# A change to a kernel

A Trainium2 kernel in raw Bass. Each change is traced through the code before it is run; then its result is given, and at the end why.

## The inputs

The reference program's inputs, by name, type and shape:

~~~text
x: float32 [8, 128, 256]
fside_S2_0: float32 [128]
ctx_2048: float32 [8, 128, 256]
g_xattn: float32 [2]
g_ffn: float32 [2]
L0_xattn_k: float32 [16, 256]
L0_ffn_router_w: float32 [256, 8]
L0_ffn_gate_w: float32 [8, 256, 256]
L0_ffn_up_w: float32 [8, 256, 256]
L0_ffn_down_w: float32 [8, 256, 256]
L0_ffn_shared_gate_w: float32 [256, 256]
L0_ffn_shared_up_w: float32 [256, 256]
L0_ffn_shared_down_w: float32 [256, 256]
L1_xattn_ssm_kernel: float32 [16, 256]
L1_xattn_D: float32 [16]
L1_ffn_gate_w: float32 [64, 256]
L1_ffn_gu_w: float32 [64, 128, 256]
L1_ffn_dp_w: float32 [64, 256, 64]
L1_ffn_sh_gate_w: float32 [64, 256]
L1_ffn_sh_up_w: float32 [64, 256]
L1_ffn_sh_down_w: float32 [256, 64]
L1_ffn_sh_gate1_w: float32 [1, 256]
~~~

## The kernel

This version passes the check below. Parts that the changes do not touch are left out, as marked.

~~~python
from contextlib import ExitStack
import concourse.bass as bass
from concourse import mybir
P = 128
B, C, L = 8, 128, 256
LT = L // P
HEAD = 8
H = C // HEAD
PAIRS = HEAD * HEAD
PAD = P - 1
KP = 384
E0, F0 = 8, 256
BLOCKS = B * C // P + E0 - 1
SLOTS = BLOCKS * P
E1, I1 = 64, 64
NP1 = E1 // 2
R1 = E1 + 1
GROUP = 4
TOK = B * C
NT = TOK // 512
WCOLS = LT * 2 * P + L
WPARTS = (slice(0, LT * 2 * P), slice(LT * 2 * P, WCOLS))
EPS = 1e-5
# ... lines 24 to 29 left out
AX = mybir.AxisListType
K_ID, K_LESS, K_HEAD = 0, P, 2 * P
# ... lines 32 to 35 left out
K_COLS = K_BLOCK + E0 * BLOCKS
# ... lines 37 to 49 left out
def gated_layers(nc, x, ctx_in, gates, skip, kp0, kp1, d1, rw0, gu0, dn0, sgu0, sdn0, rw1, w1, ws1, cst,
                 out):
    st = ExitStack()
    with st:
        def sb(name, shape, dt=F32):
            return st.enter_context(nc.sbuf_tensor(name, shape, dt))
        def sem(name):
            return st.enter_context(nc.semaphore(name))
        ffn0 = ExitStack()
        def sb0(name, shape, dt=F32):
            return ffn0.enter_context(nc.sbuf_tensor(name, shape, dt))
        kp1d = nc.dram_tensor("kp1d", [H, KP], F32, kind="Internal").ap()
        xsort = nc.dram_tensor("xsort", [SLOTS, L], F32, kind="Internal").ap()
        ysort = nc.dram_tensor("ysort", [SLOTS, L], F32, kind="Internal").ap()
        wtok = nc.dram_tensor("wtok", [R1, TOK], F32, kind="Internal").ap()
        X = sb("X", [P, B, L])
        CN = sb("CN", [P, B, L])
        CR = sb("CR", [P, B, LT, P])
        XN = sb("XN", [P, B, L])
        XS = sb("XS", [P, B, L])
        CT = sb("CT", [P, LT * B, C])
        CRT = sb("CRT", [P, LT * B, C])
        VT = sb("VT", [P, LT * B, C])
# ... lines 73 to 76 left out
        K = sb("K", [P, K_COLS])
        lessb = sb("lessb", [P, P], BF16)
        onesb = sb("onesb", [P, P], BF16)
        skipc = sb("skipc", [P, 1])
        hskip = sb("hskip", [P, P])
        gt = sb("gt", [P, 4])
        gin = sb("gin", [P, 4])
        kpt = sb("kpt", [H, KP])
        dt1 = sb("dt1", [H, 1])
        neghalf = sb("neghalf", [P, B])
# ... lines 87 to 92 stand in the diff
        WR = sb("WR", [P, 2, WCOLS])
        RW0 = sb0("RW0", [P, LT, E0])
        GU0 = sb0("GU0", [P, E0, LT, 2 * F0])
# ... lines 96 to 102 stand in the diff
        pick = sb0("pick", [P, B])
        oh = sb0("oh", [P, B, E0], BF16)
# ... lines 105 to 110 stand in the diff
        blke = sb0("blke", [1, BLOCKS, E0])
        blkf = sb0("blkf", [1, BLOCKS])
# ... lines 113 to 116 left out
        zero = sb0("zero", [P, L])
        XB = sb0("XB", [P, 2, L])
        XBT = sb0("XBT", [P, 2, LT, P])
        SG = sb0("SG", [P, 2, F0])
        HB = sb0("HB", [P, 2, F0])
        HBT = sb0("HBT", [P, 2, F0 // P, P])
        YB = sb0("YB", [P, 2, L])
        ffn0.close()
        XH = sb("XH", [P, LT * B, C], F32R)
        XL = sb("XL", [P, LT * B, C], F32R)
        WSH = sb("WSH", [P, LT * P + L], F32R)
        WSL = sb("WSL", [P, LT * P + L], F32R)
        WH = sb("WH", [P, 2, WCOLS], F32R)
# ... lines 130 to 135 stand in the diff
        HI = sb("HI", [P, NT, 512], F32R)
        LO = sb("LO", [P, NT, 512], F32R)
# ... lines 138 to 144 left out
        rden = sb("rden", [P, B])
        W1 = sb("W1", [P, B, R1])
# ... lines 147 to 153 stand in the diff
        s_const = sem("constants_made")
        s_d1 = sem("d_added")
        s_dve = sem("vector_steps")
        s_gates = sem("gates_ready")
        s_var = [sem(f"variance{n}") for n in range(4)]
        s_rstd = [sem(f"rstd{n}") for n in range(4)]
        s_xn = [sem(f"normed{n}") for n in range(4)]
        s_rev = sem("ctx_reversed")
# ... lines 162 to 167 stand in the diff
        s_conv = [sem(f"conv{a}") for a in range(2)]
        s_z = [sem(f"times_query{a}") for a in range(2)]
# ... lines 170 to 176 left out
        s_pos = sem("positions")
# ... lines 178 to 181 left out
        s_shsi = sem("shared_silu")
        s_shh = sem("shared_hidden")
        s_shdn = sem("shared_down")
        s_shadd = sem("shared_added")
# ... lines 186 to 191 left out
        s_bht = sem("block_hidden_turned")
# ... lines 193 to 196 left out
        s_yg = [sem(f"gathered{b}") for b in range(B)]
        s_raw = [sem(f"in_raw{i}") for i in range(2)]
        s_wb = [sem(f"in_weights_of_tokens{i}") for i in range(2)]
# ... lines 200 to 209 left out
        s_ssi = sem("shared1_silu")
        s_stw = sem("shared1_weighted")
        s_shi = sem("shared1_hi")
        s_slo = sem("shared1_lo")
        s_sdn = sem("shared1_down")
        s_wh = [sem("pair_high_up"), sem("pair_high_down")]
        s_wl = [sem("pair_low_up"), sem("pair_low_down")]
# ... lines 217 to 227 stand in the diff
        x_n = x.rearrange("b c l -> c b l")
        c_n = ctx_in.rearrange("b c l -> c b l")
        out_n = out.rearrange("b c l -> c b l")
        def bank(i, n=512):
            return PS[:, i, 0:n]
# ... lines 233 to 240 left out
        def head_runs(eng, body):
            body(0, True)
            with eng.Fori(1, H // GROUP) as i:
# ... lines 244 to 252 stand in the diff
                             ).then_inc(s_T[a][u], 16)
            for a, kp in ((0, kp0), (1, kp1d)):
                if a:
                    sp.wait_ge(s_in["kp1d"], 16)
# ... lines 257 to 301 left out
            for q in range(4):
                sp.wait_ge(s_end, q + 1)
                sp.dma_start(out_n[:, 2 * q:2 * q + 2, :], X[:, 2 * q:2 * q + 2, :]).then_inc(s_in["out"], 16)
            sp.wait_ge(s_in["out"], 64)
        @block.gpsimd
        def _(pool):
            pool.memset(neghalf[:], -0.5).then_inc(s_const, 1)
# ... lines 309 to 319 stand in the diff
                        h = GROUP * i + u
                        if not first or u >= 2:
                            pool.wait_ge(s_conv[a], h - 1)
                        pool.tensor_tensor(pairs(KV[:, u % 2, :]), over_j(head(left, h)), over_i(head(right, h)),
# ... lines 324 to 330 stand in the diff
            pool.wait_ge(s_in["zero"], 16)
            for b in range(B):
                pool.wait_ge(s_xs, b + 1)
                pool.indirect_dma_start(out=xsort, out_offset=bass.IndirectOffsetOnAxis(ap=sloti[:, b:b + 1], axis=0),
                                        in_=XS[:, b, :], in_offset=None).then_inc(s_scat, 16)
# ... lines 336 to 346 left out
            for b in range(B):
                pool.indirect_dma_start(out=XS[:, b, :], out_offset=None, in_=ysort,
                                        in_offset=bass.IndirectOffsetOnAxis(ap=sloti[:, b:b + 1], axis=0)
                                        ).then_inc(s_yg[b], 16)
# ... lines 351 to 356 stand in the diff
            with pool.Fori(0, NP1 // 2) as i:
                for u in range(2):
                    for part in range(2):
                        pool.wait_ge(s_wh[part], 2 * i + u + 1)
# ... lines 361 to 364 left out
        def _(act):
            act.dma_start(K[:, :], cst).then_inc(s_in["cst"], 16)
            act.dma_start(gin[:, :], gates.partition_broadcast(P)).then_inc(s_in["small"], 16)
# ... lines 368 to 414 stand in the diff
                    act.wait_ge(s_bgu, j - 1)
                act.activation(XBT[:, par, :, :], PS[:, par, 0:L].rearrange("p (k s) -> p k s", k=LT), ACT.Copy
# ... lines 417 to 438 left out
            for j in range(BLOCKS - 3, BLOCKS):
                if j + 1 < BLOCKS:
                    silu_block(j + 1, (j + 1) % 2, False)
                if j + 2 < BLOCKS:
                    turn_block(j + 2, j % 2, False)
# ... lines 444 to 451 stand in the diff
                    act.wait_ge((s_gu, s_dn)[part], 2 * p - 2)
                w = WPARTS[part]
# ... lines 454 to 503 stand in the diff
            def own(ins):
                n_own[0] += 1
# ... lines 506 to 533 stand in the diff
            dve.tensor_tensor(XS[:, :, :], XN[:, :, :], CRf, ALU.mult).then_inc(s_vc, 1)
            dve.wait_ge(s_gates, 1)
# ... lines 536 to 546 left out
            def combine(a, query):
                def body(i, first):
                    for u in range(GROUP):
# ... lines 550 to 555 left out
                        dve.tensor_tensor(pairs(z), pairs(y), over_j(head(query, h)), ALU.mult).then_inc(s_z[a], 1)
                        dve.wait_ge(s_z[a], h + 1)
# ... lines 558 to 577 stand in the diff
            dve.tensor_reduce(mx[:, :], LG[:, :, :], AX.X, ALU.max).then_inc(s_mx, 1)
# ... lines 579 to 593 left out
            settle()
            dve.wait_ge(s_xn[1], B)
# ... lines 596 to 603 stand in the diff
            settle()
            own(dve.tensor_tensor(cmpk[:, :, :], nblk[:].unsqueeze(1).broadcast_to([P, E0, E0]),
# ... lines 606 to 628 left out
            settle()
            dve.tensor_copy(blki[:, :], blkf[:, :]).then_inc(s_slot, 1)
# ... lines 631 to 643 stand in the diff
                if not first:
                    dve.wait_ge(s_bhp, j - 1)
                dve.tensor_tensor(HB[:, u, :], SG[:, u, :], PS[:, 4 + u, F0:2 * F0], ALU.mult).then_inc(s_bh, 1)
# ... lines 647 to 649 left out
                dve.tensor_copy(HBT[:, u, :, :], PS[:, 2 + u, 0:F0].rearrange("p (k s) -> p k s", k=F0 // P)
                                ).then_inc(s_bht, 1)
            for u in range(2):
                hidden(0, u, True)
            with dve.Fori(1, BLOCKS // 2) as i:
# ... lines 655 to 682 stand in the diff
                own(dve.tensor_copy(LG1[:, 4 * n:4 * n + 4, :],
                                    PS[:, 4 + n, 0:4 * R1].rearrange("p (b e) -> p b e", b=4)))
# ... lines 685 to 701 left out
            own(dve.reciprocal(rden[:, :], den[:, :]))
            settle()
# ... lines 704 to 747 stand in the diff
                dve.scalar_tensor_tensor(xq, bank(q), gt[:, 3:4], xq, ALU.mult, ALU.add).then_inc(s_end, 1)
        @block.tensor
        def _(pe):
            def turn(n, src, ready, base, free=None):
                for q in range(4):
                    t, half = q % 2, q // 2
                    ready(half)
                    if free:
                        free(q)
                    for k in range(4):
# ... lines 758 to 769 stand in the diff
            def convolve(a):
                def body(i, first):
# ... lines 772 to 784 left out
            def back(a):
                pe.wait_ge(s_red[a], H)
                for q in range(4):
                    for k in range(4):
# ... lines 789 to 795 stand in the diff
            pe.wait_ge(s_tv[1], 4)
            pe.wait_ge(s_in["rw"], 16)
            for b in range(B):
                for k in range(LT):
                    last = pe.matmul(PS[:, 4, E0 * b:E0 * b + E0], VT[:, k * B + b, :], RW0[:, k, :], start=k == 0,
# ... lines 801 to 804 left out
            def shared_up(n, f):
                for k in range(LT):
                    last = pe.matmul(bank(f), SGU0[:, k, P * f:P * f + P], tokens(k, n), start=k == 0,
# ... lines 808 to 842 stand in the diff
                    pe.wait_ge(s_bxt, j - 1)
                for k in range(LT):
                    last = pe.transpose(PS[:, par, P * k:P * k + P], XB[:, par, P * k:P * k + P], ident)
                last.then_inc(s_bx, 1)
# ... lines 847 to 867 left out
            def down_block(j, par, e, first):
# ... lines 869 to 871 left out
                for k in range(F0 // P):
                    last = pe.matmul(PS[:, 6 + par, 0:L], HBT[:, par, k, :],
                                     DN0[:, bass.ds(e, 1), k, :].rearrange("p o f -> p (o f)"), start=k == 0,
                                     stop=k == F0 // P - 1)
                last.then_inc(s_bdn, 1)
            pe.wait_ge(s_slot, 2)
# ... lines 878 to 884 stand in the diff
                    up_block(j + 1, 1 - u, expert(1 - u), first and u == 0)
                if not isinstance(j, int) or j + 2 < BLOCKS:
# ... lines 887 to 897 left out
            with pe.Fori(1, BLOCKS // 2 - 1) as i:
                for u in range(2):
# ... lines 900 to 905 stand in the diff
            back(1)
            turn(3, lambda b, t: XN[:, b, P * t:P * t + P], lambda half: pe.wait_ge(s_xn[3], 4 * half + 4), 0)
            pe.wait_ge(s_tv[3], 4)
            pe.wait_ge(s_in["rw1"], 16)
# ... lines 910 to 915 left out
            def split_product(dst, high, low, xh, xl, start, stop):
                pe.matmul(dst, high, xh, start=start, stop=False)
                pe.matmul(dst, high, xl, start=False, stop=False)
                return pe.matmul(dst, low, xh, start=False, stop=stop)
            def tok_half(t, k, n):
                return t[:, k * B + 4 * n:k * B + 4 * n + 4, :].rearrange("p b c -> p (b c)")
            pe.wait_ge(s_wsl, 1)
            pe.wait_ge(s_x1, 4)
# ... lines 924 to 938 stand in the diff
                        w = slice(P * (2 * k + g), P * (2 * k + g) + P)
                        last = split_product(bank(2 * n + g), WH[:, u, w], WL[:, u, w], tok_half(XH, k, n),
                                             tok_half(XL, k, n), k == 0, k == LT - 1)
                last.then_inc(s_gu, 1)
            def down(p, u, n, stop=False):
                pe.wait_ge(s_wl[1], p + 1)
                pe.wait_ge(s_lo, 2 * p + n + 1)
                for t in range(LT):
                    w = slice(2 * LT * P + P * t, 2 * LT * P + P * t + P)
                    last = split_product(bank(4 + 2 * t + n), WH[:, u, w], WL[:, u, w], HI[:, n, :], LO[:, n, :],
                                         False, stop)
                last.then_inc(s_dn, 1)
            up(0, 0, 0, True)
            pe.wait_ge(s_w1, 2)
            for b in range(B):
                last = pe.transpose(PS[0:R1, 4 + b // 4, P * (b % 4):P * (b % 4) + P], W1[:, b, :], ident)
# ... lines 955 to 961 stand in the diff
                    w = slice(LT * P + P * t, LT * P + P * t + P)
                    last = split_product(bank(4 + 2 * t + n), WSH[:, w], WSL[:, w], HI[:, n, :], LO[:, n, :],
                                         True, False)
                last.then_inc(s_sdn, 1)
            def pair(p, u):
# ... lines 967 to 980 stand in the diff
                last.then_inc(s_fin, 1)
INS = ["x", "ctx", "gates", "skip", "kp0", "kp1", "d1", "rw0", "gu0", "dn0", "sgu0", "sdn0", "rw1", "w1", "ws1", "cst"]
# ... lines 983 to 1021 left out
~~~

## The check

Each version is built for the chip and then run in the instruction-level simulator with its race detector on. The run must end, and the outputs must be finite and agree with the reference within bounds. A version can fail by a data race, a semaphore race, a deadlock, NaN or inf, wrong values, a read of memory that it has not written, or a refusal by the build. The simulator fills memory that was never written with NaN and refuses most reads of bytes that still belong to an earlier tile.

## Change 1, to the kernel above

~~~diff
--- before.py
+++ after.py
@@ -87,6 +87,8 @@
         stt = sb("stt", [P, B, 6])
         mv = sb("mv", [P, B, 2])
         ve = sb("ve", [P, B])
+        negmean = sb("negmean", [P, B])
+        shift = sb("shift", [P, B])
         rstd = sb("rstd", [P, B])
         RW1 = sb("RW1", [P, LT, R1])
         WS = sb("WS", [P, LT * P + L])
@@ -96,7 +98,7 @@
         DN0 = sb0("DN0", [P, E0, F0 // P, L])
         SGU0 = sb0("SGU0", [P, LT, 2 * F0])
         SDN0 = sb0("SDN0", [P, F0 // P, L])
-        HS = sb0("HS", [P, 2, 512])
+        HS = sb0("HS", [P, NT, 2, 512])
         LG = sb0("LG", [P, B, E0])
         eqm = sb0("eqm", [P, B, E0])
         mx = sb0("mx", [P, B])
@@ -105,6 +107,7 @@
         ex = sb0("ex", [P, B])
         score = sb0("score", [P, B])
         cmpk = sb0("cmpk", [P, E0, E0])
+        cnt = sb0("cnt", [P, E0])
         nblk = sb0("nblk", [P, E0])
         upto = sb0("upto", [P, E0])
         start0 = sb0("start0", [P, E0])
@@ -130,6 +133,8 @@
         WL = sb("WL", [P, 2, WCOLS], F32R)
         WB = sb("WB", [P, 2, TOK])
         WBS = sb("WBS", [I1, TOK])
+        SHS = sb("SHS", [I1, NT, 512])
+        SHU = sb("SHU", [I1, NT, 512])
         SI = sb("SI", [P, NT, 512])
         MU = sb("MU", [P, NT, 512])
         TK = sb("TK", [P, NT, 512])
@@ -147,7 +152,7 @@
         WTS = sb("WTS", [R1, TOK])
         PS = st.enter_context(nc.psum_tensor("PS", [P, 8, 512], F32))
         ident = K[:, K_ID:K_ID + P]
-        s_in = {n: sem("in_" + n) for n in ("x", "ctx", "cst", "small", "kp1", "kp1d", "rw", "sh0", "zero", "rw1", "ws1", "wtok", "wbs",
+        s_in = {n: sem("in_" + n) for n in ("x0", "x1", "ctx0", "ctx1", "cst", "small", "kp1", "kp1d", "rw", "sh0", "zero", "rw1", "ws1", "wtok", "wbs",
                                            "out")}
         s_w0 = [sem(f"in_w0_{e}") for e in range(2)]
         s_T = [[sem(f"in_toeplitz{a}_{u}") for u in range(4)] for a in range(2)]
@@ -162,6 +167,8 @@
         s_tp0 = sem("turned_in_psum0")
         s_tp = [s_tp0] + [sem(f"turned_in_psum{n}") for n in (1, 2, 3)]
         s_tv = [sem(f"turned{n}") for n in range(4)]
+        s_ct = sem("ctx_turned")
+        s_crt = sem("reversed_ctx_turned")
         s_vc = sem("v_times_ctx")
         s_skip = sem("skip_sums")
         s_kv = [sem(f"kv{a}") for a in range(2)]
@@ -217,11 +224,12 @@
         s_gu = sem("pair_gu")
         s_si = sem("pair_silu")
         s_mul = sem("pair_product")
+        s_zero1 = sem("upper_rows_zeroed")
         s_tw = sem("pair_weighted")
         s_hi = sem("pair_hi")
         s_lo = sem("pair_lo")
         s_dn = sem("pair_down")
-        s_acc = sem("sum_out_of_psum")
+        s_acc = [sem(f"sum_out_of_psum{t}") for t in range(LT)]
         s_fin = sem("final_psum")
         s_end = sem("final")
         block = st.enter_context(nc.Block())
@@ -244,9 +252,10 @@
                 body(i, False)
         @block.sync
         def _(sp):
-            for half in range(2):
-                sp.dma_start(X[:, 4 * half:4 * half + 4, :], x_n[:, 4 * half:4 * half + 4, :]).then_inc(s_in["x"], 16)
-            sp.dma_start(CN[:, :, :], c_n).then_inc(s_in["ctx"], 16)
+            for name, dst, src in (("x", X, x_n), ("ctx", CN, c_n)):
+                for half in range(2):
+                    b = slice(4 * half, 4 * half + 4)
+                    sp.dma_start(dst[:, b, :], src[:, b, :]).then_inc(s_in[name + str(half)], 16)
             def toeplitz(a, kp, h, u):
                 rows = bass.AP(tensor=kp.tensor, offset=0, ap=[[KP, H], [1, P], [1, L]])
                 sp.dma_start(TW[:, u:u + 1, :], rows[bass.ds(h, 1), :, :].rearrange("o p l -> p o l")
@@ -309,11 +318,15 @@
             pool.memset(onesb[:], 1.0).then_inc(s_const, 1)
             pool.memset(zero[:], 0.0).then_inc(s_const, 1)
             def rstd_of(n):
-                pool.wait_ge(s_const, 1)
-                pool.wait_ge(s_var[n], 1)
-                if n:
-                    pool.wait_ge(s_rstd[n - 1], 1)
-                pool.tensor_tensor(rstd[:], ve[:], neghalf[:], ALU.pow).then_inc(s_rstd[n], 1)
+                for half in range(2):
+                    b = slice(4 * half, 4 * half + 4)
+                    pool.wait_ge(s_const, 1)
+                    pool.wait_ge(s_var[n], half + 1)
+                    if n:
+                        pool.wait_ge(s_xn[n - 1], B)
+                    pool.tensor_tensor(rstd[:, b], ve[:, b], neghalf[:, b], ALU.pow).then_inc(s_rstd[n], 1)
+                    pool.wait_ge(s_rstd[n], 2 * half + 1)
+                    pool.tensor_tensor(shift[:, b], negmean[:, b], rstd[:, b], ALU.mult).then_inc(s_rstd[n], 1)
             def products(a, left, right):
                 def body(i, first):
                     for u in range(GROUP):
@@ -324,7 +337,8 @@
                                            ALU.mult).then_inc(s_kv[a], 1)
                 head_runs(pool, body)
             rstd_of(0)
-            pool.wait_ge(s_tv[0], 12)
+            pool.wait_ge(s_tv[0], 4)
+            pool.wait_ge(s_crt, 4)
             products(0, VT, CRT)
             rstd_of(1)
             pool.wait_ge(s_slot, 2)
@@ -351,6 +365,8 @@
             rstd_of(2)
             pool.wait_ge(s_conv[0], H)
             products(1, CRT, CRT)
+            pool.memset(HI[:, :, :].bitcast(F32), 0.0).then_inc(s_zero1, 1)
+            pool.memset(LO[:, :, :].bitcast(F32), 0.0).then_inc(s_zero1, 1)
             rstd_of(3)
             pool.wait_ge(s_wsh, 1)
             pool.tensor_tensor(WSL[:, :], WS[:, :], WSH[:, :].bitcast(F32), ALU.subtract).then_inc(s_wsl, 1)
@@ -368,47 +384,52 @@
             act.dma_start(skipc[:, :], skip).then_inc(s_in["small"], 16)
             act.dma_start(kpt[:, :], kp1).then_inc(s_in["kp1"], 16)
             act.dma_start(dt1[:, :], d1).then_inc(s_in["kp1"], 16)
+            def normed(n, dst):
+                for half in range(2):
+                    act.wait_ge(s_rstd[n], 2 * half + 2)
+                    for b in range(4 * half, 4 * half + 4):
+                        act.activation(dst(b), X[:, b, :].rearrange("c (t m) -> c t m", t=LT), ACT.Identity,
+                                       scale=rstd[:, b:b + 1], bias=shift[:, b:b + 1]).then_inc(s_xn[n], 1)
+            def forward(b):
+                return XN[:, b, :].rearrange("c (t m) -> c t m", t=LT)
+            normed(0, lambda b: forward(b)[:, :, ::-1])
+            for half in range(2):
+                act.wait_ge(s_in["ctx" + str(half)], 16)
+                b = slice(4 * half, 4 * half + 4)
+                act.activation(CR[:, b, :, :], CN[:, b, :].rearrange("c b (t m) -> c b t m", t=LT)[:, :, :, ::-1],
+                               ACT.Copy).then_inc(s_rev, 1)
+            def out_of_psum(n, dst, first, base, done):
+                for q in range(4):
+                    act.wait_ge(s_tp[n], first + q + 1)
+                    t, half = q % 2, q // 2
+                    act.activation(dst[:, t * B + 4 * half:t * B + 4 * half + 4, :],
+                                   PS[:, base + q, :].rearrange("p (b c) -> p b c", b=4), ACT.Copy
+                                   ).then_inc(done, 1)
+            out_of_psum(0, CRT, 8, 0, s_crt)
+            act.wait_ge(s_in["cst"], 16)
+            act.activation(lessb[:, :], K[:, K_LESS:K_LESS + P], ACT.Copy).then_inc(s_rev, 1)
+            act.wait_ge(s_in["small"], 32)
+            act.activation(gt[:, :], gin[:, :], ACT.Tanh).then_inc(s_gates, 1)
             act.dma_start(RW0[:, :, :], rw0.rearrange("(k p) e -> p k e", p=P)).then_inc(s_in["rw"], 16)
             act.dma_start(SGU0[:, :, :], sgu0.rearrange("(k p) f -> p k f", p=P)).then_inc(s_in["sh0"], 16)
             act.dma_start(SDN0[:, :, :], sdn0.rearrange("(k p) f -> p k f", p=P)).then_inc(s_in["sh0"], 16)
+            act.wait_ge(s_const, 3)
+            act.dma_start(xsort.rearrange("(j p) l -> p j l", p=P),
+                          zero[:].unsqueeze(1).broadcast_to([P, BLOCKS, L])).then_inc(s_in["zero"], 16)
             for e in range(E0):
                 act.dma_start(GU0[:, e, :, :], gu0[e].rearrange("(k p) f -> p k f", p=P)).then_inc(s_w0[0], 16)
                 act.dma_start(DN0[:, e, :, :], dn0[e].rearrange("(k p) f -> p k f", p=P)).then_inc(s_w0[1], 16)
             act.dma_start(RW1[:, :, :], rw1.rearrange("(k p) e -> p k e", p=P)).then_inc(s_in["rw1"], 16)
             act.dma_start(WS[:, :], ws1).then_inc(s_in["ws1"], 16)
-            act.wait_ge(s_const, 3)
-            act.dma_start(xsort.rearrange("(j p) l -> p j l", p=P),
-                          zero[:].unsqueeze(1).broadcast_to([P, BLOCKS, L])).then_inc(s_in["zero"], 16)
             act.wait_ge(s_d1, 1)
             act.dma_start(kp1d, kpt[:, :]).then_inc(s_in["kp1d"], 16)
-            act.wait_ge(s_in["ctx"], 16)
-            for half in range(2):
-                b = slice(4 * half, 4 * half + 4)
-                act.activation(CR[:, b, :, :], CN[:, b, :].rearrange("c b (t m) -> c b t m", t=LT)[:, :, :, ::-1],
-                               ACT.Copy).then_inc(s_rev, 1)
-            act.wait_ge(s_in["cst"], 16)
-            act.activation(lessb[:, :], K[:, K_LESS:K_LESS + P], ACT.Copy).then_inc(s_rev, 1)
-            act.wait_ge(s_in["small"], 32)
-            act.activation(gt[:, :], gin[:, :], ACT.Tanh).then_inc(s_gates, 1)
-            def out_of_psum(n, dst, first, groups, base):
-                for q in range(groups):
-                    act.wait_ge(s_tp[n], first + q + 1)
-                    t, half = q % 2, q // 2
-                    act.activation(dst[:, t * B + 4 * half:t * B + 4 * half + 4, :],
-                                   PS[:, base + q, :].rearrange("p (b c) -> p b c", b=4), ACT.Copy
-                                   ).then_inc(s_tv[n], 1)
-            out_of_psum(0, CRT, 0, 4, 0)
-            out_of_psum(0, CT, 4, 4, 4)
-            out_of_psum(0, VT, 8, 4, 0)
-            out_of_psum(1, VT, 0, 4, 0)
+            normed(1, forward)
             act.wait_ge(s_mx, 1)
             act.activation(ex[:, :], mx[:, :], ACT.Exp, scale=-1.0).then_inc(s_ex, 1)
             for n in range(2):
                 act.wait_ge(s_shgu, n + 1)
-                if n:
-                    act.wait_ge(s_shdn, n)
                 for f in range(2):
-                    act.activation(HS[:, f, :], bank(f), ACT.Silu).then_inc(s_shsi, 1)
+                    act.activation(HS[:, n, f, :], bank(f), ACT.Silu).then_inc(s_shsi, 1)
             def turn_block(j, par, first):
                 act.wait_ge(s_bx, j + 1)
                 if not first:
@@ -444,8 +465,9 @@
                 act.wait_ge(s_bdn, j + 1)
                 act.wait_ge(s_byo[j % 2], 16 * (j // 2))
                 act.activation(YB[:, j % 2, :], PS[:, 6 + j % 2, 0:L], ACT.Copy).then_inc(s_by, 1)
-            out_of_psum(2, VT, 0, 4, 0)
-            out_of_psum(3, VT, 0, 4, 0)
+            normed(2, forward)
+            normed(3, forward)
+            out_of_psum(3, VT, 0, 0, s_tv[3])
             def high(part, p, u, first):
                 act.wait_ge(s_raw[u], 16 * (p // 2 + 1) if isinstance(p, int) else first)
                 if not isinstance(p, int) or p >= 2:
@@ -454,50 +476,64 @@
                 act.activation(WH[:, u, w], WR[:, u, w], ACT.Copy).then_inc(s_wh[part], 1)
             act.wait_ge(s_in["ws1"], 16)
             act.activation(WSH[:, :], WS[:, :], ACT.Copy).then_inc(s_wsh, 1)
-            for part in range(2):
-                high(part, 0, 0, None)
+            for p in range(2):
+                for part in range(2):
+                    high(part, p, p, None)
             act.wait_ge(s_e1, 1)
             act.activation(ex1[:, :, :], ex1[:, :, :], ACT.Exp).then_inc(s_ee, 1)
             act.activation(exs[:, :], LG1[:, :, E1], ACT.Exp, scale=-1.0).then_inc(s_ee, 1)
             for n in range(NT):
                 act.wait_ge(s_sgu, n + 1)
-                act.activation(SI[0:I1, n, :], PS[0:I1, 2 * n, :], ACT.Silu).then_inc(s_ssi, 1)
-                act.activation(MU[0:I1, n, :], PS[I1:P, 2 * n, :], ACT.Copy).then_inc(s_ssi, 1)
+                act.activation(SHS[:, n, :], PS[0:I1, 6 + n, :], ACT.Silu).then_inc(s_ssi, 1)
+                act.activation(SHU[:, n, :], PS[I1:P, 6 + n, :], ACT.Copy).then_inc(s_ssi, 1)
+            def silu(p, n, first):
+                act.wait_ge(s_gu, 2 * p + n + 1)
+                if not first:
+                    act.wait_ge(s_mul, 2 * p + n - 1)
+                act.activation(SI[:, n, :], bank(2 * n), ACT.Silu).then_inc(s_si, 1)
+            def hidden_high(p, n, first):
+                act.wait_ge(s_tw, 2 * p + n + 1)
+                if first:
+                    act.wait_ge(s_sdn, n + 1)
+                else:
+                    act.wait_ge(s_dn, 2 * p + n - 1)
+                act.activation(HI[:, n, :], TK[:, n, :], ACT.Copy).then_inc(s_hi, 1)
+            silu(0, 0, True)
             for n in range(2):
                 act.wait_ge(s_wt, n + 1)
                 act.activation(WTS[:, 512 * n:512 * n + 512], PS[0:R1, 4 + n, :], ACT.Copy).then_inc(s_wts, 1)
             act.wait_ge(s_wts, 2)
             act.dma_start(wtok, WTS[:, :]).then_inc(s_in["wtok"], 16)
+            silu(0, 1, True)
+            silu(1, 0, False)
+            high(0, 2, 0, None)
+            silu(1, 1, False)
+            act.wait_ge(s_zero1, 1)
             for n in range(NT):
                 act.wait_ge(s_stw, n + 1)
-                act.activation(HI[0:I1, n, :], TK[0:I1, n, :], ACT.Copy).then_inc(s_shi, 1)
-            def pair(p, u, first, more, nxt):
+                act.activation(HI[0:I1, n, :], SHU[:, n, :], ACT.Copy).then_inc(s_shi, 1)
+            for n in range(NT):
+                hidden_high(0, n, True)
+            hidden_high(1, 0, False)
+            high(1, 2, 0, None)
+            hidden_high(1, 1, False)
+            def pair(p, u, more, nxt):
                 for n in range(NT):
-                    act.wait_ge(s_gu, 2 * p + n + 1)
-                    if not first:
-                        act.wait_ge(s_mul, 2 * p + n - 1)
-                    act.activation(SI[:, n, :], bank(2 * n), ACT.Silu).then_inc(s_si, 1)
+                    silu(p, n, False)
                     if n == 0 and more:
                         high(0, p + 1, 1 - u, nxt)
-                    act.wait_ge(s_tw, 2 * p + n + 1)
-                    if first:
-                        act.wait_ge(s_sdn, n + 1)
-                    else:
-                        act.wait_ge(s_dn, 2 * p + n - 1)
-                    act.activation(HI[:, n, :], TK[:, n, :], ACT.Copy).then_inc(s_hi, 1)
+                    hidden_high(p, n, False)
                     if n == 1 and more:
                         high(1, p + 1, 1 - u, nxt)
-            pair(0, 0, True, True, None)
-            pair(1, 1, False, True, None)
             with act.Fori(1, NP1 // 2 - 1) as i:
-                pair(2 * i, 0, False, True, 16 * (i + 1))
-                pair(2 * i + 1, 1, False, True, 16 * (i + 2))
-            pair(NP1 - 2, 0, False, True, None)
-            pair(NP1 - 1, 1, False, False, None)
-            act.wait_ge(s_dn, 2 * NP1)
-            for n in range(NT):
+                pair(2 * i, 0, True, 16 * (i + 1))
+                pair(2 * i + 1, 1, True, 16 * (i + 2))
+            pair(NP1 - 2, 0, True, None)
+            pair(NP1 - 1, 1, False, None)
+            for n in range(NT):
+                act.wait_ge(s_dn, 2 * NP1 - 1 + n)
                 act.activation(OT[:, 4 * n:4 * n + 4, :].rearrange("p b c -> p (b c)"), bank(4 + n), ACT.Copy
-                               ).then_inc(s_acc, 1)
+                               ).then_inc(s_acc[0], 1)
         @block.vector
         def _(dve):
             n_own = [0]
@@ -506,28 +542,35 @@
                 ins.then_inc(s_dve, 1)
             def settle():
                 dve.wait_ge(s_dve, n_own[0])
-            def norm_stats(n, ready=None):
-                for b in range(B):
-                    if ready:
-                        ready(b)
-                    own(dve.bn_stats(stt[:, b, :], X[:, b, :]))
-                settle()
-                for b in range(B):
-                    own(dve.bn_aggr(mv[:, b, :], stt[:, b, :]))
-                settle()
-                dve.tensor_scalar_add(ve[:], mv[:, :, 1], EPS).then_inc(s_var[n], 1)
-                dve.wait_ge(s_rstd[n], 1)
-            def normed(n, b, dst):
-                dve.tensor_scalar(dst, X[:, b, :].rearrange("c (t m) -> c t m", t=LT), mv[:, b, 0:1],
-                                  rstd[:, b:b + 1], ALU.subtract, ALU.mult).then_inc(s_xn[n], 1)
+            def norm_stats(n, before):
+                for half in range(2):
+                    before(half)
+                    for b in range(4 * half, 4 * half + 4):
+                        own(dve.bn_stats(stt[:, b, :], X[:, b, :]))
+                    settle()
+                    for b in range(4 * half, 4 * half + 4):
+                        own(dve.bn_aggr(mv[:, b, :], stt[:, b, :]))
+                    settle()
+                    b = slice(4 * half, 4 * half + 4)
+                    if n:
+                        dve.wait_ge(s_rstd[n - 1], 4)
+                    own(dve.tensor_scalar(negmean[:, b], mv[:, b, 0], -1.0, None, ALU.mult))
+                    dve.tensor_scalar_add(ve[:, b], mv[:, b, 1], EPS).then_inc(s_var[n], 1)
+                    settle()
+            def out_of_psum(n, dst, first, base, done):
+                for q in range(4):
+                    dve.wait_ge(s_tp[n], first + q + 1)
+                    t, half = q % 2, q // 2
+                    dve.tensor_copy(dst[:, t * B + 4 * half:t * B + 4 * half + 4, :],
+                                    PS[:, base + q, :].rearrange("p (b c) -> p b c", b=4)).then_inc(done, 1)
+            norm_stats(0, lambda half: dve.wait_ge(s_in["x" + str(half)], 16))
+            out_of_psum(0, VT, 0, 0, s_tv[0])
+            out_of_psum(0, CT, 4, 4, s_ct)
             dve.wait_ge(s_in["kp1"], 32)
             dve.tensor_tensor(kpt[:, PAD:PAD + 1], kpt[:, PAD:PAD + 1], dt1[:, :], ALU.add).then_inc(s_d1, 1)
-            norm_stats(0, lambda b: dve.wait_ge(s_in["x"], 32) if b == 0 else None)
-            for b in range(B):
-                normed(0, b, XN[:, b, :].rearrange("c (t m) -> c t m", t=LT)[:, :, ::-1])
             dve.wait_ge(s_in["cst"], 16)
             dve.wait_ge(s_in["small"], 32)
-            dve.wait_ge(s_rev, 3)
+            dve.wait_ge(s_rev, 2)
             dve.wait_ge(s_xn[0], B)
             own(dve.tensor_scalar(hskip[:, :], K[:, K_HEAD:K_HEAD + P], skipc[:, 0:1], None, ALU.mult))
             CRf = CR[:, :, :, :].rearrange("c b t m -> c b (t m)")
@@ -558,20 +601,19 @@
                         dve.tensor_reduce(head(OT, h), pairs(z).rearrange("p a i j -> p a j i"), AX.X, ALU.add
                                           ).then_inc(s_red[a], 1)
                 head_runs(dve, body)
-            def add_back(a, g):
-                for q in range(4):
+            def add_back(a, g, half):
+                for q in range(2 * half, 2 * half + 2):
                     dve.wait_ge(s_back[a], q + 1)
                     own(dve.scalar_tensor_tensor(X[:, 2 * q:2 * q + 2, :].rearrange("c b l -> c (b l)"), bank(4 + q),
                                                  g, X[:, 2 * q:2 * q + 2, :].rearrange("c b l -> c (b l)"),
                                                  ALU.mult, ALU.add))
                 settle()
-            dve.wait_ge(s_tv[0], 12)
+            dve.wait_ge(s_ct, 4)
             settle()
             combine(0, CT)
-            add_back(0, gt[:, 0:1])
-            norm_stats(1)
-            for b in range(B):
-                normed(1, b, XN[:, b, :].rearrange("c (t m) -> c t m", t=LT))
+            norm_stats(1, lambda half: add_back(0, gt[:, 0:1], half))
+            dve.wait_ge(s_kv[0], H)
+            out_of_psum(1, VT, 0, 0, s_tv[1])
             dve.wait_ge(s_lg, 1)
             own(dve.tensor_copy(LG[:, :, :], PS[:, 4, 0:B * E0].rearrange("p (b e) -> p b e", b=B)))
             settle()
@@ -596,8 +638,10 @@
             for b in range(B):
                 dve.tensor_scalar(XS[:, b, :], XN[:, b, :], score[:, b:b + 1], None, ALU.mult).then_inc(s_xs, 1)
             dve.wait_ge(s_pos, 1)
-            cnt = PS[:, 5, B * E0:B * E0 + E0]
-            own(dve.tensor_tensor(cmpk[:, :, :], cnt.unsqueeze(2).broadcast_to([P, E0, E0]),
+            own(dve.tensor_reduce(cnt[:, :], PS[:, 5, B * E0:2 * B * E0].rearrange("p (b e) -> p e b", b=B), AX.X,
+                                  ALU.add))
+            settle()
+            own(dve.tensor_tensor(cmpk[:, :, :], cnt[:].unsqueeze(2).broadcast_to([P, E0, E0]),
                                   K[:, K_FULL:K_FULL + E0 * E0].rearrange("p (e k) -> p e k", e=E0), ALU.is_gt))
             settle()
             own(dve.tensor_reduce(nblk[:, :], cmpk[:, :, :], AX.X, ALU.add))
@@ -631,13 +675,7 @@
             for n in range(2):
                 for f in range(2):
                     dve.wait_ge(s_shsi, 2 * n + f + 1)
-                    dve.tensor_tensor(HS[:, f, :], HS[:, f, :], bank(2 + f), ALU.mult).then_inc(s_shh, 1)
-                for q in range(2):
-                    dve.wait_ge(s_shdn, n + 1)
-                    b = slice(4 * n + 2 * q, 4 * n + 2 * q + 2)
-                    dve.scalar_tensor_tensor(X[:, b, :].rearrange("c b l -> c (b l)"), bank(6 + q), gt[:, 1:2],
-                                             X[:, b, :].rearrange("c b l -> c (b l)"), ALU.mult, ALU.add
-                                             ).then_inc(s_shadd, 1)
+                    dve.tensor_tensor(HS[:, n, f, :], HS[:, n, f, :], bank(2 + f), ALU.mult).then_inc(s_shh, 1)
             def hidden(i, u, first, j=None):
                 j = 2 * i + u if j is None else j
                 dve.wait_ge(s_bsi, j + 1)
@@ -655,28 +693,31 @@
                 for u in range(2):
                     hidden(i, u, False)
             hidden(0, (BLOCKS - 1) % 2, False, BLOCKS - 1)
-            def gathered(b):
-                dve.wait_ge(s_yg[b], 16)
-                if b == 0:
-                    dve.wait_ge(s_shadd, 4)
-                own(dve.scalar_tensor_tensor(X[:, b, :], XS[:, b, :], gt[:, 1:2], X[:, b, :], ALU.mult, ALU.add))
+            for q in range(4):
+                dve.wait_ge(s_shdn, q // 2 + 1)
+                b = slice(2 * q, 2 * q + 2)
+                dve.scalar_tensor_tensor(X[:, b, :].rearrange("c b l -> c (b l)"), bank(q), gt[:, 1:2],
+                                         X[:, b, :].rearrange("c b l -> c (b l)"), ALU.mult, ALU.add
+                                         ).then_inc(s_shadd, 1)
+            def gathered(half):
+                dve.wait_ge(s_shadd, 4)
+                for b in range(4 * half, 4 * half + 4):
+                    dve.wait_ge(s_yg[b], 16)
+                    own(dve.scalar_tensor_tensor(X[:, b, :], XS[:, b, :], gt[:, 1:2], X[:, b, :], ALU.mult, ALU.add))
                 settle()
             norm_stats(2, gathered)
-            for b in range(B):
-                normed(2, b, XN[:, b, :].rearrange("c (t m) -> c t m", t=LT))
+            out_of_psum(2, VT, 0, 0, s_tv[2])
             dve.wait_ge(s_tv[2], 4)
             dve.wait_ge(s_red[0], H)
             combine(1, VT)
-            add_back(1, gt[:, 2:3])
-            norm_stats(3)
-            for b in range(B):
-                normed(3, b, XN[:, b, :].rearrange("c (t m) -> c t m", t=LT))
+            norm_stats(3, lambda half: add_back(1, gt[:, 2:3], half))
             for q in range(4):
-                dve.wait_ge(s_tv[3], q + 1)
+                dve.wait_ge(s_tp[3], q + 1)
                 part = slice((q % 2) * B + 4 * (q // 2), (q % 2) * B + 4 * (q // 2) + 4)
-                own(dve.tensor_copy(XH[:, part, :], VT[:, part, :]))
+                turned = PS[:, q, :].rearrange("p (b c) -> p b c", b=4)
+                own(dve.tensor_copy(XH[:, part, :], turned))
                 settle()
-                dve.tensor_tensor(XL[:, part, :], VT[:, part, :], XH[:, part, :].bitcast(F32), ALU.subtract
+                dve.tensor_tensor(XL[:, part, :], turned, XH[:, part, :].bitcast(F32), ALU.subtract
                                   ).then_inc(s_x1, 1)
             for n in range(2):
                 dve.wait_ge(s_lg1, n + 1)
@@ -704,44 +745,55 @@
             dve.tensor_tensor(W1[:, :, 0:E1], keep[:, :, :], rden[:].unsqueeze(2).broadcast_to([P, B, E1]), ALU.mult
                               ).then_inc(s_w1, 1)
             dve.reciprocal(W1[:, :, E1], exs[:, :]).then_inc(s_w1, 1)
-            own(dve.memset(HI[I1:P, :, :].bitcast(F32), 0.0))
-            own(dve.memset(LO[I1:P, :, :].bitcast(F32), 0.0))
-            settle()
-            for n in range(NT):
-                t = slice(512 * n, 512 * n + 512)
+            def product(p, n, first):
+                dve.wait_ge(s_si, 2 * p + n + 1)
+                if not first:
+                    dve.wait_ge(s_tw, 2 * p + n - 1)
+                dve.tensor_tensor(MU[:, n, :], SI[:, n, :], bank(2 * n + 1), ALU.mult).then_inc(s_mul, 1)
+            def weighted(p, u, n, rounds):
+                dve.wait_ge(s_wb[u], 32 * rounds)
+                dve.wait_ge(s_mul, 2 * p + n + 1)
+                dve.tensor_tensor(TK[:, n, :], MU[:, n, :], WB[:, u, 512 * n:512 * n + 512], ALU.mult
+                                  ).then_inc(s_tw, 1)
+            def hidden_low(p, n):
+                dve.wait_ge(s_hi, 2 * p + n + 1)
+                dve.tensor_tensor(LO[:, n, :], TK[:, n, :], HI[:, n, :].bitcast(F32), ALU.subtract
+                                  ).then_inc(s_lo, 1)
+            for n in range(NT):
                 dve.wait_ge(s_ssi, 2 * n + 2)
-                own(dve.tensor_tensor(MU[0:I1, n, :], SI[0:I1, n, :], MU[0:I1, n, :], ALU.mult))
-                settle()
-                dve.wait_ge(s_in["wbs"], 16)
-                dve.tensor_tensor(TK[0:I1, n, :], MU[0:I1, n, :], WBS[:, t], ALU.mult).then_inc(s_stw, 1)
+                own(dve.tensor_tensor(SHU[:, n, :], SHS[:, n, :], SHU[:, n, :], ALU.mult))
+            product(0, 0, True)
+            product(0, 1, True)
+            settle()
+            dve.wait_ge(s_in["wbs"], 16)
+            for n in range(NT):
+                dve.tensor_tensor(SHU[:, n, :], SHU[:, n, :], WBS[:, 512 * n:512 * n + 512], ALU.mult
+                                  ).then_inc(s_stw, 1)
+            dve.wait_ge(s_zero1, 2)
             for n in range(NT):
                 dve.wait_ge(s_shi, n + 1)
-                dve.tensor_tensor(LO[0:I1, n, :], TK[0:I1, n, :], HI[0:I1, n, :].bitcast(F32), ALU.subtract
+                dve.tensor_tensor(LO[0:I1, n, :], SHU[:, n, :], HI[0:I1, n, :].bitcast(F32), ALU.subtract
                                   ).then_inc(s_slo, 1)
+            for n in range(NT):
+                weighted(0, 0, n, 1)
             dve.wait_ge(s_slo, 2)
-            def pair(i, u, first):
-                p = 2 * i + u
-                for n in range(NT):
-                    dve.wait_ge(s_si, 2 * p + n + 1)
-                    if not first or u:
-                        dve.wait_ge(s_tw, 2 * p + n - 1 if not first or u or n else 1)
-                    dve.tensor_tensor(MU[:, n, :], SI[:, n, :], bank(2 * n + 1), ALU.mult).then_inc(s_mul, 1)
-                    dve.wait_ge(s_wb[u], 32 * (i + 1))
-                    dve.wait_ge(s_mul, 2 * p + n + 1)
-                    dve.tensor_tensor(TK[:, n, :], MU[:, n, :], WB[:, u, 512 * n:512 * n + 512], ALU.mult
-                                      ).then_inc(s_tw, 1)
-                    dve.wait_ge(s_hi, 2 * p + n + 1)
-                    dve.tensor_tensor(LO[:, n, :], TK[:, n, :], HI[:, n, :].bitcast(F32), ALU.subtract
-                                      ).then_inc(s_lo, 1)
-            for u in range(2):
-                pair(0, u, True)
+            for n in range(NT):
+                hidden_low(0, n)
+            for n in range(NT):
+                product(1, n, False)
+                dve.wait_ge(s_lo, n + 1)
+                weighted(1, 1, n, 1)
+                hidden_low(1, n)
             with dve.Fori(1, NP1 // 2) as i:
                 for u in range(2):
-                    pair(i, u, False)
-            dve.wait_ge(s_dn, 2 * NP1)
-            for n in range(NT):
+                    for n in range(NT):
+                        product(2 * i + u, n, False)
+                        weighted(2 * i + u, u, n, i + 1)
+                        hidden_low(2 * i + u, n)
+            for n in range(NT):
+                dve.wait_ge(s_dn, 2 * NP1 - 1 + n)
                 dve.tensor_copy(OT[:, B + 4 * n:B + 4 * n + 4, :].rearrange("p b c -> p (b c)"), bank(6 + n)
-                                ).then_inc(s_acc, 1)
+                                ).then_inc(s_acc[1], 1)
             for q in range(4):
                 dve.wait_ge(s_fin, q + 1)
                 xq = X[:, 2 * q:2 * q + 2, :].rearrange("c b l -> c (b l)")
@@ -758,12 +810,12 @@
                         last = pe.transpose(PS[:, base + q, P * k:P * k + P], src(4 * half + k, t), ident)
                     last.then_inc(s_tp[n], 1)
             pe.wait_ge(s_in["cst"], 16)
-            turn(0, lambda b, t: CR[:, b, t, :], lambda half: pe.wait_ge(s_rev, half + 1), 0)
-            turn(0, lambda b, t: CN[:, b, P * t:P * t + P], lambda half: None, 4)
-            turn(0, lambda b, t: XN[:, b, P * t:P * t + P], lambda half: pe.wait_ge(s_xn[0], 4 * half + 4), 0,
+            turn(0, lambda b, t: XN[:, b, P * t:P * t + P], lambda half: pe.wait_ge(s_xn[0], 4 * half + 4), 0)
+            turn(0, lambda b, t: CN[:, b, P * t:P * t + P], lambda half: pe.wait_ge(s_in["ctx" + str(half)], 16), 4)
+            turn(0, lambda b, t: CR[:, b, t, :], lambda half: pe.wait_ge(s_rev, half + 1), 0,
                  lambda q: pe.wait_ge(s_tv[0], q + 1))
             pe.wait_ge(s_vc, 1)
-            pe.wait_ge(s_tv[0], 8)
+            pe.wait_ge(s_ct, 4)
             for q in range(4):
                 pe.matmul(bank(4 + q), hskip[:, :], XS[:, 2 * q:2 * q + 2, :].rearrange("c b l -> c (b l)"),
                           start=True, stop=True).then_inc(s_skip, 1)
@@ -789,7 +841,7 @@
                         b, t = 2 * q + k // 2, k % 2
                         last = pe.transpose(PS[:, 4 + q, P * k:P * k + P], OT[:, t * B + b, :], ident)
                     last.then_inc(s_back[a], 1)
-            pe.wait_ge(s_tv[0], 12)
+            pe.wait_ge(s_crt, 4)
             convolve(0)
             back(0)
             turn(1, lambda b, t: XN[:, b, P * t:P * t + P], lambda half: pe.wait_ge(s_xn[1], 4 * half + 4), 0)
@@ -808,35 +860,29 @@
                                      stop=k == LT - 1)
                 return last
             def shared_down(n):
-                pe.wait_ge(s_shh, 2 * n + 2)
-                if n:
-                    pe.wait_ge(s_shadd, 2)
                 for b in range(4):
                     for k in range(2):
-                        last = pe.matmul(PS[:, 6 + b // 2, L * (b % 2):L * (b % 2) + L], HS[:, k, P * b:P * b + P],
-                                         SDN0[:, k, :], start=k == 0, stop=k == 1)
+                        last = pe.matmul(PS[:, 2 * n + b // 2, L * (b % 2):L * (b % 2) + L],
+                                         HS[:, n, k, P * b:P * b + P], SDN0[:, k, :], start=k == 0, stop=k == 1)
                 last.then_inc(s_shdn, 1)
             pe.wait_ge(s_in["sh0"], 32)
             shared_up(0, 0)
-            shared_up(0, 1)
             pe.wait_ge(s_oh, 1)
+            pe.wait_ge(s_rev, 3)
             pos = PS[:, 5, 0:B * E0]
             pe.matmul(pos, lessb[:, :], oh[:, :, :].rearrange("p b e -> p (b e)"), start=True, stop=True)
             for d in range(1, B):
                 pe.matmul(PS[:, 5, E0 * d:B * E0], onesb[:, :], oh[:, 0:B - d, :].rearrange("p b e -> p (b e)"),
                           start=False, stop=True, skip_group_check=True)
-            for b in range(B):
-                last = pe.matmul(PS[:, 5, B * E0:B * E0 + E0], onesb[:, :], oh[:, b, :], start=False,
-                                 stop=True, skip_group_check=True)
-            last.then_inc(s_pos, 1)
+            pe.matmul(PS[:, 5, B * E0:2 * B * E0], onesb[:, :], oh[:, :, :].rearrange("p b e -> p (b e)"), start=True,
+                      stop=True).then_inc(s_pos, 1)
+            shared_up(0, 1)
             shared_up(0, 2)
             shared_up(0, 3).then_inc(s_shgu, 1)
             pe.wait_ge(s_shh, 2)
             for f in range(3):
                 shared_up(1, f)
             shared_up(1, 3).then_inc(s_shgu, 1)
-            shared_down(0)
-            shared_down(1)
             def turn_block(j, par, first, loads):
                 pe.wait_ge(s_xb[par], 16 * loads)
                 if not first:
@@ -878,7 +924,6 @@
             pe.wait_ge(s_w0[0], 16 * E0)
             pe.wait_ge(s_w0[1], 16 * E0)
             pe.wait_ge(s_shh, 4)
-            pe.wait_ge(s_shadd, 4)
             def step(j, u, first, loads):
                 turn_hidden(j, u, first)
                 if not isinstance(j, int) or j + 1 < BLOCKS:
@@ -900,6 +945,10 @@
                     step(2 * i + u, u, False, i + 2)
             for j in range(BLOCKS - 3, BLOCKS):
                 step(j, j % 2, False, j // 2 + 2)
+            pe.wait_ge(s_bht, BLOCKS)
+            for n in range(2):
+                shared_down(n)
+            pe.wait_ge(s_shadd, 4)
             turn(2, lambda b, t: XN[:, b, P * t:P * t + P], lambda half: pe.wait_ge(s_xn[2], 4 * half + 4), 0)
             pe.wait_ge(s_tv[2], 4)
             convolve(1)
@@ -924,15 +973,13 @@
             for n in range(NT):
                 for k in range(LT):
                     w = slice(P * k, P * k + P)
-                    last = split_product(bank(2 * n), WSH[:, w], WSL[:, w], tok_half(XH, k, n), tok_half(XL, k, n),
+                    last = split_product(bank(6 + n), WSH[:, w], WSL[:, w], tok_half(XH, k, n), tok_half(XL, k, n),
                                          k == 0, k == LT - 1)
                 last.then_inc(s_sgu, 1)
             def up(p, u, n, first):
                 if n == 0:
                     pe.wait_ge(s_wl[0], p + 1)
-                if first:
-                    pe.wait_ge(s_ssi, 2 * n + 2)
-                else:
+                if not first:
                     pe.wait_ge(s_mul, 2 * p + n - 1)
                 for g in range(2):
                     for k in range(LT):
@@ -955,7 +1002,10 @@
                 if b % 4 == 3:
                     last.then_inc(s_wt, 1)
             up(0, 0, 1, True)
+            for n in range(NT):
+                up(1, 1, n, False)
             pe.wait_ge(s_wts, 2)
+            pe.wait_ge(s_ssi, 4)
             for n in range(NT):
                 pe.wait_ge(s_slo, n + 1)
                 for t in range(LT):
@@ -967,14 +1017,16 @@
                 for n in range(NT):
                     up(p, u, n, False)
                     down(p - 1, 1 - u, n)
-            with pe.Fori(0, NP1 // 2 - 1) as i:
+            for n in range(NT):
+                down(0, 0, n)
+            with pe.Fori(1, NP1 // 2) as i:
                 for u in range(2):
-                    pair(2 * i + u + 1, 1 - u)
-            pair(NP1 - 1, 1)
+                    pair(2 * i + u, u)
             for n in range(NT):
                 down(NP1 - 1, 1, n, True)
-            pe.wait_ge(s_acc, 4)
             for q in range(4):
+                for t in range(LT):
+                    pe.wait_ge(s_acc[t], q // 2 + 1)
                 for k in range(4):
                     b, t = 2 * q + k // 2, k % 2
                     last = pe.transpose(PS[:, q, P * k:P * k + P], OT[:, t * B + b, :], ident)
~~~

### Trace

1. Hunks in order.
- New SBUF tensors: `negmean`, `shift`, `cnt`, `SHS`, `SHU`. `HS` grows to [P, NT, 2, 512].
- Semaphores: x and ctx split by half; `s_ct`, `s_crt`, `s_zero1` added; `s_acc` becomes two.
- sync: X and CN load by halves.
- gpsimd: `rstd_of` by halves also makes `shift`; HI and LO are zeroed after `products(1, ...)`.
- scalar: takes over `normed`; copies CRT and VT(3) out of PSUM; weight DMAs move later; pairs 0 and 1 are unrolled.
- vector: `norm_stats` by halves; copies VT(0,1,2) and CT; shared add moves after the blocks; XH/XL read PSUM; `product`, `weighted`, `hidden_low` are split.
- tensor: turn order VT, CT, CRT; counts widen to 64 columns; `shared_down` moves after the blocks into banks 0-3; shared1 up uses banks 6, 7; pairs 0 and 1 run ahead.

2. Norm chain. Vector writes `negmean` and `ve`, then increments `s_var[n]`. The `negmean` write is `own` without that increment, but it precedes the incrementing instruction on an in-order engine, and `settle()` follows. GpSimd waits `half + 1`, makes rstd (count 2*half+1), waits that count, then makes `shift` (2*half+2). Scalar waits 2, then 4. Reuse: rstd and shift wait `s_xn[n - 1]` = 8; `negmean` and `ve` wait `s_rstd[n - 1]` = 4. The arithmetic X*rstd - mean*rstd equals the old form.

3. Do X or XN get overwritten while Scalar still reads or PE still turns? Add-back 0 follows the Vector wait `s_xn[0], B`. Shared add follows `s_xn[1], B`. Add-back 1 follows `s_tp[2]`, which needs `s_xn[2]`. In `norm_stats(1)`, half 1 writes X[4:8] while Scalar reads X[0:4]: disjoint. `normed(1)` overwrites XN only after the first two groups of back(0), which follow PE's `s_vc` wait, so the XS product is finished.

4. First turns. `s_tp[0]` 1-4 is VT (banks 0-3), 5-8 CT (4-7), 9-12 CRT (0-3, each behind `s_tv[0], q + 1`). Copy offsets 0, 4, 8 match. Skip matmuls into 4-7 wait `s_ct` 4; `convolve(0)` waits `s_crt` 4. Scalar reaches the CRT copy after `normed(0)` and both CR halves, none needing `s_d1`, so there is no cycle. PE reads `lessb` after `s_rev` 3. VT(1) overwrites what GpSimd multiplies, but `s_kv[0], H` precedes it.

5. Counts. The group in bank 5 columns 64-127 uses start=True, which by the Trainium skill's PSUM page clears the bank's bits, not its data. All position matmuls were issued earlier and none adds afterwards, so pos survives. The reduce over b gives the same counts as before.

6. Shared FFN 0. Without the `s_shdn` wait, could n=1 overwrite HS? It now has its own slot. Up 1 into banks 0-3 waits `s_shh` 2, which implies the silu reads. Blocks start after `s_shh` 4. `shared_down(n)` writes banks 2n and 2n+1 after `s_bht` 15; banks 0-1 were released by the `s_bxt` waits. Vector reads bank q for batches 2q, 2q+1: for q=3, n=1 and local b 2,3, which matches. Turn 2 waits `s_shadd` 4. Vector gets there after `hidden`, with no reverse dependency.

7. Early zeroing. HI and LO overlay the first FFN's space. The last `products(1)` trips wait `s_conv[1]`, and PE reaches that after the blocks, `shared_down` and turn 2. The gathers precede norm 2. The old users are finished. Scalar waits `s_zero1` 1 before HI, Vector waits 2 before LO; both increments come from one engine. Rows 64-127 are thus zero before PE reads them behind `s_slo`.

8. Turn 3. Scalar copies `PS[:, base + q, :]` to VT after `s_tp[3]` q+1, and Vector reads the same bank after the same count. Nothing orders them. No bytes are written by either, so it is no data race by address. The PSUM page warns that two engines on one bank × quadrant collide even as two reads. Whether the simulator's detector reports read with read is not shown; this remains the main doubt. PE reuse is covered by `s_tv[3]` 4 and `s_x1` 4.

9. Shared1 and pair start. Shared gates go to banks 6, 7; W1 turns to 4, 5; ups to 0-3. Shared down into 4-7 waits `s_wts` 2 and `s_ssi` 4. SHU is read by Vector after `s_ssi` 2n+2, multiplied, settled, and multiplied by WBS. HI is made from it after `s_stw`, LO after `s_shi`.
Scalar: silu(0,0) needs `s_gu` 1, which PE issues before the W1 turns; silu(0,1), then silu(1,0) with `s_mul` 1, silu(1,1) with `s_mul` 2. Vector does both `product(0, n)` before the stw waits. PE's up(1,1,n) waits `s_mul` 1 and 2. No cycle.

10. Do the high copies now block? `high(.,1)` comes before WTS and `high(0, 2)` before any `s_tw`. Both need `s_raw`, and the sync loads and their order against the WB loads are left out, so this cannot be closed. The visible part holds: high(0,2) needs `s_gu` 2; high(1,2) needs `s_dn` 2, supplied by down(0,0,1), which needs `s_lo` 2, already past at hidden_low(0,1).

11. Counts in loops. hidden_high(1,0) waits `s_tw` 3 and `s_dn` 1; hidden_high(1,1) waits 4 and 2. At p=2, high(0,3) waits raw 32 = 16*(3//2+1). At p=3, high(0,4) waits 48. Scalar Fori(1,15) covers p 2-29, then 30 and 31. PE and Vector Fori(1,16) cover 2-31. LO reuse follows `s_hi`, behind `s_dn` 2p+n-1, exactly down(p-1,n). TK reuse follows hidden_low(p-1,n) in Vector order, and the `s_mul` wait of a later product closes it.

12. End. down(31,.,0) makes `s_dn` 63 and writes banks 4, 6; Scalar reads 4, Vector 6, while PE writes 5, 7. Final turns wait each `s_acc[t]` at q//2+1; q=1 uses batches 2,3 from n=0. This closes.

13. Operands: `XL` has one PSUM input; GpSimd touches only SBUF; the scalar bias is a [P, 1] slice. Growth is 4 KiB in each overlaid phase; the total cannot be formed because several declarations are left out.

14. No certain fault appears. The expected result is a pass. The riskiest new write is the early zeroing of HI and LO, closed by the `s_conv[1]` waits inside `products(1, CRT, CRT)`. Remaining risks are a bank conflict report in turn 3, then a hang through the unseen load order.

Verdict before the run: it passes the check (chance of passing: 66 in 100).

### Result

The version failed with a data race.

~~~text
PsumBankConflict: PSUM bank conflict (core 0): Activation READ(PS) and the earlier DVE READ(PS) both use PSUM bank 0, partitions 0-31, and nothing orders them: the earlier instruction is DVE instruction #261 and engine Activation is only synchronized with DVE instructions through #260.
Prior Instruction I-1413 : DVE TensorCopy wait:S[turned_in_psum3]>=1 out=[dt.float32r@XH_set:[[2048, 128], [1, 512]]] in=[dt.float32@PS_set:[[4096, 128], [1, 512]]]  update:S[vector_steps]++1
Current Instruction I-727 : ACT Activation wait:S[turned_in_psum3]>=1 out=[dt.float32@VT_set:[[2048, 128], [1, 512]]] in=[dt.float32@PS_set:[[4096, 128], [1, 512]], 0, 1, 0] func=ActivationFunctionType.Copy  update:S[turned3]++1
~~~

## Trying a fix

Step 8 found this. Activation I-727 is the Scalar copy of bank 0 into `VT`, and DVE I-1413 is the Vector copy into `XH`; both wait `turned_in_psum3` >= 1. A repair can order the two readers of each bank q. `s_tv[3]`, at q + 1, already marks the Scalar read finished, so Vector can wait for it.

~~~diff
--- before.py
+++ after.py
@@ -713,5 +713,5 @@
             norm_stats(3, lambda half: add_back(1, gt[:, 2:3], half))
             for q in range(4):
-                dve.wait_ge(s_tp[3], q + 1)
+                dve.wait_ge(s_tv[3], q + 1)
                 part = slice((q % 2) * B + 4 * (q // 2), (q % 2) * B + 4 * (q // 2) + 4)
                 turned = PS[:, q, :].rearrange("p (b c) -> p b c", b=4)
~~~

Scalar copies bank q before its increment of `s_tv[3]`, so both Vector reads of that bank follow it; Scalar's next copy uses another bank. PE reuses banks 0-3 only after `s_x1` 4. Scalar's copies need nothing from these Vector steps, so no cycle arises. The main risk is a fault that this one hid, likely in the early high copies, whose `s_raw` loads are left out. No space or count changes. Chance of passing: 74 in 100.

The patched version passed the check.

The pass confirms that waiting on `s_tv[3]` at q + 1 closes the conflict, and that the `s_raw` loads, which the forecast could judge only by a guess at left-out lines, block nothing in the simulator; the patched version was not run on a chip. The patch cures the fault. Vector still reads PSUM, as the change intended, and gives up only starting on a bank alongside Scalar's copy of it.

## Why change 1 failed

The rule is in the Trainium skill's PSUM page: two engines on one bank and quadrant must be ordered, reads against reads included. Before the change Vector waited `s_tv[3]` at q + 1 and read `VT`, so Scalar was the only reader of the bank.

The page measured ScalarE-read with VectorE-read raising `PSUM_COLLISION` on 20 of 20 executes, mostly with wrong data. In the failing version both reads start from one semaphore, so harm on a chip is likely.

The trace in hindsight. Step 8 left the pair as a doubt because "Whether the simulator's detector reports read with read is not shown", and step 14 demoted it to a remaining risk behind a pass. The PSUM page that step 8 cited includes reads against reads, which made the pair a fault of the kernel whatever the detector reports. "No data race by address" was the wrong test, since the rule is by bank and quadrant. The overlap also needed no rare schedule, as Scalar gave Vector no count in between. Step 14's "No certain fault appears" is therefore false.

Step 13 also miscounts the growth: `HS` adds 4 KiB per partition in the first phase, but `SHS` and `SHU` at 4 KiB each add 8 KiB in the second. That slip did not cause the failure, since the patched version keeps both tensors and passes.

The recounts of `s_dn` 63 and the `s_mul` and `s_tw` waits hold. The zeroing of HI and LO, called riskiest, stands unchanged in the patched version, as does the load order that step 10 left open; no fault was reported for either.

To carry over. When a change moves a read from an SBUF copy to the PSUM bank it came from, check whether every other engine's access to that bank and quadrant is ordered against the new read; a wait on the same count of the same semaphore does not order two readers. Two unordered reads of one bank and quadrant by different engines are a fault in themselves.
